# A change to a kernel

A Trainium2 kernel in raw Bass. Each change is traced through the code before it is run; then its result is given, and at the end why.

## The inputs

The reference program's inputs, by name, type and shape:

~~~text
L0_attn_hidden_states: float32 [4, 1024, 256]
L0_attn_q_w: float32 [256, 2048]
L0_attn_k_w: float32 [256, 2048]
L0_attn_v_w: float32 [256, 2048]
L0_attn_q_conv_w: float32 [2048, 4]
L0_attn_k_conv_w: float32 [2048, 4]
L0_attn_v_conv_w: float32 [2048, 4]
L0_attn_f_w1: float32 [256, 128]
L0_attn_f_w2: float32 [128, 2048]
L0_attn_b_w: float32 [256, 16]
L0_attn_A_log: float32 [16]
L0_attn_dt_bias: float32 [2048]
L0_attn_g_w1: float32 [256, 128]
L0_attn_g_w2: float32 [128, 2048]
L0_attn_g_b2: float32 [2048]
L0_attn_o_norm_w: float32 [128]
L0_attn_o_w: float32 [2048, 256]
L0_ffn_Wr: float32 [16, 256]
L0_ffn_bias: float32 [16]
L0_ffn_Wg: float32 [16, 256, 128]
L0_ffn_Wu: float32 [16, 256, 128]
L0_ffn_Wd: float32 [16, 128, 256]
L0_ffn_sWg: float32 [256, 128]
L0_ffn_sWu: float32 [256, 128]
L0_ffn_sWd: float32 [128, 256]
~~~

## The kernel

This version passes the check below. Parts that the changes do not touch are left out, as marked.

~~~python
from contextlib import ExitStack
import numpy as np
import concourse.bass as bass
from concourse import mybir
FP = mybir.dt.float32
U32 = mybir.dt.uint32
ALU = mybir.AluOpType
ACT = mybir.ActivationFunctionType
B, T, D = 4, 1024, 256
H, DK = 16, 128
P = 128
KT = D // P
NCH = T // P
TAPS = 4
HALO = TAPS - 1
W = P + HALO
LEVELS = 7
HALF = P // 2
PRIMED = 1
E = 16
I = 128
EPS_NORM, EPS_L2, EPS_TOPK, EPS_LN = 1e-5, 1e-6, 1e-9, 1e-5
def build(nc, a, out):
    ctx = ExitStack()
    with ctx:
        def sb(name, shape, dt=FP):
            return ctx.enter_context(nc.sbuf_tensor(name, shape, dt))
        def ps(name):
            return ctx.enter_context(nc.psum_tensor(name, [P, 512], FP))
        def sem(name):
            return ctx.enter_context(nc.semaphore(name))
        def sems(name, n):
            return [sem(f"{name}{k}") for k in range(n)]
        XT = KT * (NCH + 1) * B * W
        XF = NCH * B * P
# ... lines 36 to 52 left out
        ident = sb("ident", [P, P])
# ... lines 54 to 61 left out
        FQ = sb("FQ", [P, 2, B, P])
        KR = sb("KR", [P, B, P])
        PB = sb("PB", [P, B * (P - 1)])
        NT = sb("NT", [P, LEVELS, B, P])
        XL = sb("XL", [P, LEVELS, B, P])
        TM = sb("TM", [P, B, P])
        TT = sb("TT", [P, B, P])
        AT = sb("AT", [P, B, P])
        R = sb("R", [P, B, P])
        U = sb("U", [P, B, P])
        KRt = sb("KRt", [P, B, P])
        S = sb("S", [P, B, P])
        gt = sb("gt", [P, B, P])
        G = sb("G", [P, B, P])
# ... lines 76 to 107 left out
        pj = ctx.enter_context(nc.psum_tensor("pj", [P, 2, 2, 512], FP))
        b4, b5, b6, b7 = ps("b4"), ps("b5"), ps("b6"), ps("b7")
        pair = [pj[:, n].rearrange("p a (x w) -> p (a x) w", x=2) for n in range(2)]
        xnat = pre[:].rearrange("p a b n -> p (a b n)").rearrange("p (b n) -> p b n", b=B)
# ... lines 112 to 114 left out
        sums_qk = pj[:, 0, 0, 0:2 * B].rearrange("p (x b) -> p x b", x=2)
        def quad(bank):
            return bank[:, 0:512].rearrange("p (b n) -> p b n", b=B)
        def halves(ap, n):
            v = ap.rearrange("p b (m two n) -> p b m two n", two=2, n=n)
            return v[:, :, :, 0, :], v[:, :, :, 1, :]
        def part(bank, lo, n):
            return bank[:, lo:lo + B * HALF].rearrange("p (b m n) -> p b m n", b=B, n=n)
        s_const = sem("s_const")
        s_chain = {k: sem(f"s_chain_{k}") for k in ("pool", "dve", "act")}
        s_ld = sem("s_ld")
        s_xin, s_xtr, s_xcp, s_xtc, s_xfm, s_xfc = (sem(n) for n in ("s_xin", "s_xtr", "s_xcp", "s_xtc", "s_xfm", "s_xfc"))
        s_bm, s_bc, s_apm = sem("s_bm"), sem("s_bc"), sem("s_apm")
        w_loaded = sems("w_loaded", 5)
        proj_done = sems("proj_done", 5)
# ... lines 130 to 132 left out
        silu_done = sems("silu_done", 3)
        sq_done = sems("sq_done", 2)
        sums_done, sums_read, inv_done, nxt1, nxt_done, cur_done = (
            sem(n) for n in ("sums_done", "sums_read", "inv_done", "nxt1", "nxt_done", "cur_done"))
        f_abs, f_relu, f_exp, f_ln, f_w1, f_sub, f_add, f_sum, d_exp, d_done, gate_done = (
            sem(n) for n in ("f_abs", "f_relu", "f_exp", "f_ln", "f_w1", "f_sub", "f_add", "f_sum", "d_exp", "d_done", "gate_done"))
        init_done, tt_init, diag_done, vt_done, at_init, vp_done = (
            sem(n) for n in ("init_done", "tt_init", "diag_done", "vt_done", "at_init", "vp_done"))
        x_mm, x_done, t_mm, t_add, kr_init = (sem(n) for n in ("x_mm", "x_done", "t_mm", "t_add", "kr_init"))
        lvl_mm = sem("lvl_mm")
        blk_done = sem("blk_done")
        lvl_upd = sem("lvl_upd")
        kk_done = sem("kk_done")
        qk_done = sem("qk_done")
        tt_mm = sem("tt_mm")
        tt_add = sem("tt_add")
        krt_mm, krt_done, y_mm, r_done, u_mm, u_done, o_mm, s_mm, s_done = (
            sem(n) for n in ("krt_mm", "krt_done", "y_mm", "r_done", "u_mm", "u_done", "o_mm", "s_mm", "s_done"))
        g_done, o2_done, osum_mm, ms_done, ms_eps, ms_pow, r_ready, out_mm, acc_done = (
            sem(n) for n in ("g_done", "o2_done", "osum_mm", "ms_done", "ms_eps", "ms_pow", "r_ready", "out_mm", "acc_done"))
        m_w = sem("m_w")
        (m_x, m_y, m_st, m_ag, m_ep, m_rs, m_x1, m_tr, m_xT, m_lg, m_lb, m_mx, m_nm, m_ex, m_de, m_rc, m_pr, m_tp, m_ti, m_tf,
         m_ts, m_te, m_tr2, m_tw, m_s0, m_s1, m_we, m_seed, m_fin, m_s2, m_st2, m_ag2, m_ep2, m_rs2, m_yo, m_out) = (
            sem(n) for n in ("m_x m_y m_st m_ag m_ep m_rs m_x1 m_tr m_xT m_lg m_lb m_mx m_nm m_ex m_de m_rc m_pr m_tp m_ti m_tf "
                             "m_ts m_te m_tr2 m_tw m_s0 m_s1 m_we m_seed m_fin m_s2 m_st2 m_ag2 m_ep2 m_rs2 m_yo m_out").split())
        gu_mm, silu_e, h_e, ht_mm, ht_e, dn_mm = (sem(n) for n in ("gu_mm", "silu_e", "h_e", "ht_mm", "ht_e", "dn_mm"))
        def wait(eng, s, value):
            if isinstance(value, int) and value <= 0:
                return
            eng.wait_ge(s, value)
        def upto(l, i, first=0):
            return i * (LEVELS - first) + (l - first + 1)
        def over_quads(eng, stage_a, body):
            stage_a(0, 0, 0)
            with eng.Fori(0, H) as h:
                with eng.Fori(0, NCH - 1) as c:
                    body(h * NCH + c, h, c, h, c + 1)
                body(h * NCH + (NCH - 1), h, NCH - 1, h + 1, 0)
        def bcast(ap, shape):
            return ap.to_broadcast(shape)
        block = ctx.enter_context(nc.Block())
        names = ("q", "k", "v")
        @block.sync
        def _(sp):
            for s in (o_mm, r_ready, acc_done, s_done, o2_done, osum_mm, s_bm, s_xcp, s_xfc, s_bc, m_seed, m_s2, m_out,
                      h_e, ht_e, ht_mm):
                sp.sem_inc(s, PRIMED)
            n = 0
            for dst, src in (
                (convw[:, 0, 0:H], a["q_conv_w"].rearrange("(h p) t -> p h t", p=P)),
                (convw[:, 1, 0:H], a["k_conv_w"].rearrange("(h p) t -> p h t", p=P)),
# ... lines 184 to 194 left out
            ):
                sp.dma_start(dst, src, allow_slow_non_contiguous=True).then_inc(s_ld, 16)
                n += 1
            def weights(h, prev):
                for x, name in enumerate(("q_w", "k_w", "v_w")):
                    wait(sp, proj_done[x], prev)
                    sp.dma_start(wqkv[:, x], a[name].rearrange("(k p) (h n) -> p k h n", p=P, n=DK)[:, :, h, :]
                                 ).then_inc(w_loaded[x], 16)
                for x, (dst, name) in enumerate(((wf2, "f_w2"), (wg2, "g_w2"))):
                    wait(sp, proj_done[3 + x], prev)
                    sp.dma_start(dst[:], a[name].rearrange("p (h n) -> p h n", n=DK)[:, h, :]).then_inc(w_loaded[3 + x], 16)
# ... lines 206 to 226 left out
            def store(g):
                sp.wait_ge(m_yo, (g + 1) * B)
                sp.dma_start(odst[:, g], yo).then_inc(m_out, 16)
# ... lines 230 to 236 left out
        def _(pool):
            cnt = [0]
            def link(ins):
                cnt[0] += 1
                ins.then_inc(s_chain["pool"], 1)
                pool.wait_ge(s_chain["pool"], cnt[0])
# ... lines 243 to 261 left out
            def stage_a(j, h, c):
                pool.wait_ge(f_w1, j + 1)
                nc.gpsimd.tensor_tensor(fsp[:, 3], fsp[:, 1], fsp[:, 3], ALU.subtract).then_inc(f_sub, 1)
                pool.wait_ge(f_relu, j + 1)
                pool.wait_ge(f_sub, j + 1)
                nc.gpsimd.tensor_tensor(fsp[:, 3], fsp[:, 3], fsp[:, 0], ALU.add).then_inc(f_add, 1)
                pool.wait_ge(f_add, j + 1)
                pool.wait_ge(f_ln, j + 1)
                nc.gpsimd.tensor_tensor(fsp[:, 3], fsp[:, 3], fsp[:, 2], ALU.add).then_inc(f_sum, 1)
            def stage_a_cols(j, h, c):
                pool.wait_ge(sums_read, j + 1)
                nc.gpsimd.tensor_tensor(sinv[:], ssum[:], mhalf[:, 0:2 * B].rearrange("p (x b) -> p x b", x=2), ALU.pow
                                        ).then_inc(inv_done, 1)
                pool.wait_ge(inv_done, j + 1)
                wait(pool, cur_done, j)
                nc.gpsimd.tensor_tensor(nxt[:, 0], sinv[:, 1], beta[:, h, c, :], ALU.mult).then_inc(nxt1, 1)
                nc.gpsimd.tensor_tensor(nxt[:, 3], sinv[:, 0], sinv[:, 0], ALU.mult)
                nc.gpsimd.tensor_copy(nxt[:, 2], sinv[:, 0])
                pool.wait_ge(nxt1, j + 1)
                nc.gpsimd.tensor_tensor(nxt[:, 1], nxt[:, 0], sinv[:, 1], ALU.mult).then_inc(nxt_done, 1)
            def stage_a_keep(j, h, c):
                pool.wait_ge(d_exp, j + 1)
                nc.gpsimd.tensor_tensor(qkd[:, 3, :, 0], qkd[:, 3, :, 0], bcast(keep[:, bass.ds(c, 1)], [P, B]), ALU.mult
                                        ).then_inc(d_done, 1)
            def prologue(j, h, c):
                pool.wait_ge(s_bc, PRIMED + NCH)
                stage_a(j, h, c)
                stage_a_keep(j, h, c)
                stage_a_cols(j, h, c)
# ... lines 291 to 293 left out
            def blocks(l):
                if l == 0:
                    return qkd[:, 3].rearrange("p b n -> p (b n)")
                return PB[:, off[l - 1]:off[l]]
            def body(i, h, c, hn, cn):
                pool.wait_ge(silu_done[1], i + 1)
                pool.wait_ge(o_mm, PRIMED + i)
                pool.wait_ge(d_done, i + 1)
                nc.gpsimd.tensor_tensor(FQ[:, 0], qkd[:, 1], qkd[:, 3], ALU.mult)
                pool.wait_ge(silu_done[0], i + 1)
                nc.gpsimd.tensor_tensor(FQ[:, 1], qkd[:, 0], qkd[:, 3], ALU.mult).then_inc(init_done, 1)
                for l in range(LEVELS):
                    n = 1 << l
                    pl = blocks(l).rearrange("p (m two) -> p m two", two=2)
                    if l:
                        pool.wait_ge(blk_done, upto(l - 1, i))
                    nc.gpsimd.tensor_tensor(blocks(l + 1), pl[:, :, 0], pl[:, :, 1], ALU.mult).then_inc(blk_done, 1)
                    pool.wait_ge(lvl_mm, upto(l, i))
                    if l == 0:
                        pool.wait_ge(init_done, i + 1)
                    else:
                        pool.wait_ge(lvl_upd, upto(l - 1, i))
                    kl, _ = halves(KR[:], n)
                    kl = kl.rearrange("p b m n -> p (b m) n")
                    nc.gpsimd.tensor_tensor(kl, kl, bcast(pl[:, :, 1:2], [P, B * HALF // n, n]), ALU.mult)
                    fr = FQ[:].rearrange("p x b (m two n) -> p x (b m) two n", two=2, n=n)[:, :, :, 1, :]
                    nc.gpsimd.tensor_tensor(fr, fr, bcast(pl[:, :, 0:1].unsqueeze(1), [P, 2, B * HALF // n, n]), ALU.mult
                                            ).then_inc(lvl_upd, 1)
                    if l == 1:
                        stage_a(i + 1, hn, cn)
                    if l == 3:
                        stage_a_keep(i + 1, hn, cn)
                stage_a_cols(i + 1, hn, cn)
                pool.wait_ge(ms_eps, i + 1)
                nc.gpsimd.tensor_tensor(rr[:, 1], rr[:, 0], mhalf[:, 0:B], ALU.pow).then_inc(ms_pow, 1)
                pool.wait_ge(ms_pow, i + 1)
                nc.gpsimd.tensor_tensor(rr[:, 2], rr[:, 1], cur[:, 2], ALU.mult).then_inc(r_ready, 1)
# ... lines 331 to 337 left out
        def _(act):
# ... lines 339 to 344 left out
            nc.scalar.mul(negA[:, 0:H], negA[:, 0:H], -1.0).then_inc(s_chain["act"], 1)
            nc.scalar.copy(wrT[:], b4[:, 64:64 + KT * E].rearrange("p (k e) -> p k e", k=KT)).then_inc(s_chain["act"], 1)
            nc.scalar.mul(ow[:], ow[:], onw[:]).then_inc(s_chain["act"], 1)
            act.wait_ge(s_chain["act"], 4)
            with act.Fori(0, NCH) as c:
                act.wait_ge(s_xtr, c + 1)
                act.wait_ge(s_bm, PRIMED + c)
                nc.scalar.copy(xs, pj[:, 0].rearrange("p a n -> p (a n)")).then_inc(s_xcp, 1)
                act.wait_ge(s_xfm, c + 1)
                nc.scalar.copy(xf[:, c], b5[:])
                nc.scalar.copy(xg[:, c], b6[:]).then_inc(s_xfc, 1)
                act.wait_ge(s_bm, PRIMED + c + 1)
                nc.scalar.activation(beta[:, 0:H, c, :].rearrange("p h b -> p b h"),
                                     b7[:, 0:B * H].rearrange("p (b h) -> p b h", b=B), ACT.Sigmoid).then_inc(s_bc, 1)
            def tap(x, j, h):
                act.wait_ge(proj_done[x], j + 1)
                if x == 2:
                    act.wait_ge(silu_done[0], j + 1)
                elif x == 0:
                    wait(act, silu_done[2], j)
                else:
                    wait(act, silu_done[1], j)
                nc.scalar.activation(pre[:, x % 2], pair[x % 2][:, :, 0:P], ACT.Copy, scale=convw[:, x, h, 0:1]
                                     ).then_inc(tap_done[x], 1)
            def silu(x, j):
                act.wait_ge(conv_done[x], j + 1)
                wait(act, init_done, j)
                wait(act, vt_done, j)
                nc.scalar.activation(qkd[:, x], pre[:, x % 2], ACT.Silu).then_inc(silu_done[x], 1)
            def square(x, j):
                act.wait_ge(silu_done[x], j + 1)
                wait(act, sums_done, j)
                if x == 0:
                    wait(act, osum_mm, PRIMED + j - 1)
                nc.scalar.activation(sq[:, x], qkd[:, x], ACT.Square).then_inc(sq_done[x], 1)
            def f_start(j, h):
                act.wait_ge(proj_done[3], j + 1)
                wait(act, f_sum, j)
                f = quad(bank_f)
                nc.scalar.activation(fsp[:, 1], f, ACT.Abs, bias=dtb[:, bass.ds(h, 1)]).then_inc(f_abs, 1)
                nc.scalar.activation(fsp[:, 0], f, ACT.Relu, bias=dtb[:, bass.ds(h, 1)]).then_inc(f_relu, 1)
            def f_e(j):
                act.wait_ge(f_abs, j + 1)
                nc.scalar.activation(fsp[:, 1], fsp[:, 1], ACT.Exp, scale=-1.0).then_inc(f_exp, 1)
            def f_l(j):
                act.wait_ge(f_exp, j + 1)
                nc.scalar.activation(fsp[:, 2], fsp[:, 1], ACT.Ln, bias=1.0).then_inc(f_ln, 1)
            def f_d(j, h):
                act.wait_ge(f_sum, j + 1)
                wait(act, lvl_upd, upto(0, j - 1))
                wait(act, blk_done, upto(0, j - 1))
                nc.scalar.activation(qkd[:, 3], fsp[:, 3], ACT.Exp, scale=negA[:, bass.ds(h, 1)]).then_inc(d_exp, 1)
            def gate(j, h):
                act.wait_ge(proj_done[4], j + 1)
                wait(act, g_done, j)
                nc.scalar.activation(gt[:], quad(bank_g), ACT.Tanh, bias=gb2h[:, bass.ds(h, 1)], scale=0.5).then_inc(gate_done, 1)
            def prologue(j, h, c):
                f_start(j, h)
                f_e(j)
                f_l(j)
                tap(0, j, h)
                f_d(j, h)
                tap(1, j, h)
                silu(0, j)
                square(0, j)
                tap(2, j, h)
                silu(1, j)
                square(1, j)
                silu(2, j)
                gate(j, h)
            def body(i, h, c, hn, cn):
                j = i + 1
                f_start(j, hn)
                f_e(j)
                f_l(j)
                tap(0, j, hn)
                f_d(j, hn)
                tap(1, j, hn)
                silu(0, j)
                square(0, j)
                silu(1, j)
                square(1, j)
                act.wait_ge(krt_mm, i + 1)
                nc.scalar.copy(KRt[:], quad(b4)).then_inc(krt_done, 1)
                tap(2, j, hn)
                silu(2, j)
                act.wait_ge(u_mm, i + 1)
                nc.scalar.copy(U[:], quad(b5)).then_inc(u_done, 1)
                act.wait_ge(g_done, i + 1)
                act.wait_ge(sums_done, j + 1)
                nc.scalar.activation(sq[:, 0], quad(b6), ACT.Square).then_inc(o2_done, 1)
                gate(j, hn)
            over_quads(act, prologue, body)
            with act.Fori(0, NCH) as g:
                act.wait_ge(m_tr, g + 1)
                nc.scalar.copy(x1T, pj[:, 0].rearrange("p a n -> p (a n)").rearrange("p (k n) -> p k n", k=KT)).then_inc(m_xT, 1)
                act.wait_ge(m_nm, g + 1)
                for b in range(B):
                    nc.scalar.activation(logit[:, b], logit[:, b], ACT.Exp, bias=nmax[:, b:b + 1],
                                         accum_out=den[:, 0, b:b + 1]).then_inc(m_ex, 1)
# ... lines 445 to 448 left out
                with act.Fori(0, E // 2) as e2:
                    for s in range(2):
# ... lines 451 to 454 left out
                        act.wait_ge(ht_mm, PRIMED + n + 1)
                        nc.scalar.copy(hT[s], quad(b4)).then_inc(ht_e, 1)
                act.wait_ge(ht_mm, PRIMED + n0 + E + 1)
                nc.scalar.copy(hT[0], quad(b4)).then_inc(ht_e, 1)
        @block.vector
        def _(dve):
            with dve.Fori(0, NCH) as c:
# ... lines 462 to 466 left out
                ins.then_inc(s_xtc, 1)
            def conv(x, j, h, taps=range(1, TAPS)):
                src = pair[x % 2]
                for t in taps:
                    if t == 1:
                        dve.wait_ge(tap_done[x], j + 1)
                    else:
                        dve.wait_ge(conv_step[x], 2 * j + t - 1)
                    nc.vector.scalar_tensor_tensor(
                        pre[:, x % 2], src[:, :, t:t + P], convw[:, x, h, t:t + 1], pre[:, x % 2], ALU.mult, ALU.add
                    ).then_inc(conv_done[x] if t == HALO else conv_step[x], 1)
            def f_low(j):
                dve.wait_ge(f_exp, j + 1)
                wait(dve, d_exp, j)
                nc.vector.tensor_scalar(fsp[:, 3], fsp[:, 1], 1.0, 1.0, ALU.add, ALU.subtract).then_inc(f_w1, 1)
            def sums(j):
                dve.wait_ge(sums_done, j + 1)
                wait(dve, nxt_done, j)
                nc.vector.tensor_scalar(ssum[:, 1], sums_qk[:, 1], EPS_L2, None, ALU.add)
                nc.vector.tensor_scalar(ssum[:, 0], sums_qk[:, 0], EPS_L2, float(DK), ALU.add, ALU.mult).then_inc(sums_read, 1)
            def prologue(j, h, c):
                f_low(j)
                conv(0, j, h)
                conv(1, j, h)
                conv(2, j, h)
                sums(j)
            def body(i, h, c, hn, cn):
                j = i + 1
                def level(l):
                    n = 1 << l
                    pp = quad(b4).rearrange("p b (x m n) -> p b x m n", x=2, n=n)
                    mk = bcast(mask[:, l].rearrange("p (m n) -> p m n", n=n).unsqueeze(1), [P, B, HALF // n, n])
                    dve.wait_ge(lvl_mm, upto(l, i))
                    if l == 0:
                        dve.wait_ge(at_init, i + 1)
                    else:
                        dve.wait_ge(qk_done, upto(l - 1, i))
                    _, right = halves(NT[:, l], n)
                    nc.vector.tensor_tensor(right, pp[:, :, 0], mk, ALU.mult).then_inc(kk_done, 1)
                    _, right = halves(AT[:], n)
                    nc.vector.copy_predicated(right, mk.bitcast(U32), pp[:, :, 1]).then_inc(qk_done, 1)
                def x_scale(l):
                    n = 1 << l
                    dve.wait_ge(x_mm, upto(l, i))
                    left, _ = halves(XL[:, l], n)
                    nc.vector.tensor_tensor(left, part(b5, 0, n),
                                            bcast(cur[:, 1].unsqueeze(2).unsqueeze(3), [P, B, HALF // n, n]),
                                            ALU.mult).then_inc(x_done, 1)
                def add_t(l):
                    n = 1 << l
                    dve.wait_ge(t_mm, i * (LEVELS - 1) + l + 1)
                    if l == 0:
                        dve.wait_ge(tt_init, i + 1)
                    else:
                        dve.wait_ge(t_add, i * (LEVELS - 1) + l)
                    left, _ = halves(TM[:], n)
                    nc.vector.tensor_tensor(left, left, part(b6, 0, n), ALU.add).then_inc(t_add, 1)
                def add_tt(l):
                    n = 1 << l
                    dve.wait_ge(tt_mm, upto(l, i))
                    if l:
                        dve.wait_ge(tt_add, upto(l - 1, i))
                    _, right = halves(TT[:], n)
                    nc.vector.tensor_tensor(right, right, part(b7, 0, n), ALU.add).then_inc(tt_add, 1)
                dve.wait_ge(o_mm, PRIMED + i)
                dve.wait_ge(silu_done[1], i + 1)
                nc.vector.tensor_copy(KR[:], qkd[:, 1]).then_inc(kr_init, 1)
                nc.vector.tensor_copy(TM[:], bcast(ident[:].unsqueeze(1), [P, B, P]))
                nc.vector.tensor_copy(TT[:], bcast(ident[:].unsqueeze(1), [P, B, P])).then_inc(tt_init, 1)
                dve.wait_ge(nxt_done, i + 1)
                dve.wait_ge(r_ready, PRIMED + i)
                nc.vector.tensor_copy(cur[:, 0], nxt[:, 0])
                nc.vector.tensor_scalar(cur[:, 1], nxt[:, 1], -1.0, None, ALU.mult)
                nc.vector.tensor_scalar(cur[:, 2], nxt[:, 2], 0.5, None, ALU.mult)
                nc.vector.tensor_scalar(cur[:, 3], nxt[:, 3], 1.0 / DK, None, ALU.mult).then_inc(cur_done, 1)
                dve.wait_ge(diag_done, i + 1)
                nc.vector.tensor_tensor(AT[:], quad(b7), bcast(ident[:].unsqueeze(1), [P, B, P]), ALU.mult).then_inc(at_init, 1)
                dve.wait_ge(vt_done, i + 1)
                dve.wait_ge(cur_done, i + 1)
                nc.vector.tensor_tensor(R[:], quad(b5), bcast(cur[:, 0].unsqueeze(2), [P, B, P]), ALU.mult).then_inc(vp_done, 1)
                level(0)
                level(1)
                x_scale(0)
                f_low(j)
                add_t(0)
                level(2)
                add_tt(0)
                x_scale(1)
                add_t(1)
                level(3)
                add_tt(1)
                conv(0, j, hn, (1,))
                x_scale(2)
                conv(0, j, hn, (2,))
                add_t(2)
                level(4)
                add_tt(2)
                conv(0, j, hn, (3,))
                x_scale(3)
                add_t(3)
                level(5)
                add_tt(3)
                conv(1, j, hn, (1,))
                x_scale(4)
                conv(1, j, hn, (2,))
                add_t(4)
                level(6)
                add_tt(4)
                conv(1, j, hn, (3,))
                x_scale(5)
                add_t(5)
                add_tt(5)
                conv(2, j, hn, (1,))
                x_scale(6)
                conv(2, j, hn, (2,))
                dve.wait_ge(y_mm, i + 1)
                dve.wait_ge(vp_done, i + 1)
                for b in range(B):
                    ins = nc.vector.scalar_tensor_tensor(R[:, b], quad(b4)[:, b], cur[:, 1, b:b + 1], R[:, b], ALU.mult, ALU.add)
                ins.then_inc(r_done, 1)
                add_tt(6)
                conv(2, j, hn, (3,))
                sums(j)
                dve.wait_ge(o_mm, PRIMED + i + 1)
                dve.wait_ge(gate_done, i + 1)
                nc.vector.scalar_tensor_tensor(G[:], gt[:], 1.0, quad(b6), ALU.add, ALU.mult).then_inc(g_done, 1)
                dve.wait_ge(s_mm, i + 1)
                dve.wait_ge(lvl_upd, upto(6, i))
                dve.wait_ge(blk_done, upto(6, i))
                p128 = PB[:, B * (P - 2):B * (P - 1)]
                for b in range(B):
                    ins = nc.vector.scalar_tensor_tensor(S[:, b], S[:, b], p128[:, b:b + 1], quad(b7)[:, b], ALU.mult, ALU.add)
                ins.then_inc(s_done, 1)
                dve.wait_ge(osum_mm, PRIMED + i + 1)
                nc.vector.tensor_tensor(rr[:, 0], b5[:, 0:B], cur[:, 3], ALU.mult).then_inc(ms_done, 1)
                dve.wait_ge(ms_done, i + 1)
                nc.vector.tensor_scalar(rr[:, 0], rr[:, 0], EPS_NORM, None, ALU.add).then_inc(ms_eps, 1)
                dve.wait_ge(out_mm, i + 1)
                dve.wait_ge(r_ready, PRIMED + i + 1)
                for b in range(B):
                    bank = (b4, b6)[b // 2]
                    o = acc[:, c, b, :]
                    ins = nc.vector.scalar_tensor_tensor(o, bank[:, (b % 2) * D:(b % 2 + 1) * D], rr[:, 2, b:b + 1], o,
                                                         ALU.mult, ALU.add)
                    if b % 2:
                        ins.then_inc(acc_done, 1)
            dve.wait_ge(s_const, 1)
            over_quads(dve, prologue, body)
            def carry_wait():
                nc.vector.memset(scrap[:], 0.0)
            def normed(src, dst, st, ag, ep, rs, done, g):
                for b in range(B):
                    nc.vector.bn_stats(stats[:, b], src[:, b]).then_inc(st, 1)
                dve.wait_ge(st, B * (g + 1))
                carry_wait()
                for b in range(B):
                    nc.vector.bn_aggr(mv[:, b], stats[:, b]).then_inc(ag, 1)
                dve.wait_ge(ag, B * (g + 1))
                nc.vector.tensor_scalar(rstd[:], mv[:, :, 1], EPS_LN, None, ALU.add).then_inc(ep, 1)
                dve.wait_ge(rs, g + 1)
                for b in range(B):
                    nc.vector.tensor_scalar(dst[:, b], src[:, b], mv[:, b, 0:1], rstd[:, b:b + 1], ALU.subtract, ALU.mult
                                            ).then_inc(done, 1)
            with dve.Fori(0, NCH) as g:
                dve.wait_ge(m_x, 16 * (g + 1))
                dve.wait_ge(m_seed, PRIMED + g)
                dve.wait_ge(acc_done, PRIMED + 2 * H * NCH)
                nc.vector.tensor_tensor(x1[:], xn[:], acc[:, g], ALU.add).then_inc(m_y, 1)
                dve.wait_ge(m_y, g + 1)
                normed(x1, x1, m_st, m_ag, m_ep, m_rs, m_x1, g)
                dve.wait_ge(m_lg, g + 1)
                nc.vector.tensor_tensor(logit, b4[:, 0:B * E].rearrange("p (b e) -> p b e", b=B),
                                        bcast(rbias[:].unsqueeze(1), [P, B, E]), ALU.add).then_inc(m_lb, 1)
                dve.wait_ge(m_lb, g + 1)
                nc.vector.reduce_max(nmax[:], logit, mybir.AxisListType.X).then_inc(m_mx, 1)
# ... lines 642 to 645 left out
                dve.wait_ge(m_rc, g + 1)
                nc.vector.tensor_tensor(logit, logit, bcast(den[:, 1].unsqueeze(2), [P, B, E]), ALU.mult).then_inc(m_pr, 1)
                dve.wait_ge(m_pr, g + 1)
                carry_wait()
# ... lines 650 to 656 left out
                nc.vector.tensor_copy(topf, topi).then_inc(m_tf, 1)
                nc.vector.tensor_tensor(tsum[:], top[:, :, 0], top[:, :, 1], ALU.add).then_inc(m_ts, 1)
                dve.wait_ge(m_ts, g + 1)
                nc.vector.tensor_scalar(tsum[:], tsum[:], EPS_TOPK, None, ALU.add).then_inc(m_te, 1)
                dve.wait_ge(m_te, g + 1)
                nc.vector.reciprocal(tsum[:], tsum[:]).then_inc(m_tr2, 1)
                dve.wait_ge(m_tr2, g + 1)
                nc.vector.tensor_tensor(tw[:], top[:, :, 0:2], bcast(tsum[:].unsqueeze(2), [P, B, 2]), ALU.mult).then_inc(m_tw, 1)
                dve.wait_ge(m_tw, g + 1)
                dve.wait_ge(m_tf, g + 1)
# ... lines 667 to 671 left out
                dve.wait_ge(m_s1, B * (g + 1))
                nc.vector.tensor_tensor(wexp[:, 0:E].rearrange("p e b -> p b e"), wsel[:, 0], wsel[:, 1], ALU.add).then_inc(m_we, 1)
                dve.wait_ge(m_we, g + 1)
                n0 = g * (E + 1)
# ... lines 676 to 699 left out
        def _(pe):
            def mm(o, l, r, start=True, stop=True, **kw):
                return nc.tensor.matmul(o, l, r, start=start, stop=stop, **kw)
            pe.wait_ge(s_ld, 16 * 13)
# ... lines 704 to 730 left out
            pe.wait_ge(s_chain["act"], 4)
            def proj(x, j, h, c, part_of=(0, 1)):
                pe.wait_ge(w_loaded[x], 16 * h + 16)
                if 0 not in part_of:
                    pass
                elif x == 0:
                    wait(pe, sums_read, j)
                elif x == 1:
                    pe.wait_ge(f_relu, j + 1)
                elif x == 2:
                    pe.wait_ge(conv_done[0], j + 1)
                for half in part_of:
                    for k in range(KT):
                        ins = mm(pair[x % 2][:, 2 * half:2 * half + 2, 0:W], wqkv[:, x, k], xT[:, k, c, 2 * half:2 * half + 2, :],
                                 start=(k == 0), stop=(k == KT - 1))
                if 1 in part_of:
                    ins.then_inc(proj_done[x], 1)
            def proj_f(j, h, c):
                pe.wait_ge(w_loaded[3], 16 * h + 16)
                wait(pe, gate_done, j)
                mm(bank_f, wf2[:], xf[:, c]).then_inc(proj_done[3], 1)
            def proj_g(j, h, c):
                pe.wait_ge(w_loaded[4], 16 * h + 16)
                pe.wait_ge(conv_done[1], j + 1)
                mm(bank_g, wg2[:], xg[:, c]).then_inc(proj_done[4], 1)
            def sums(j):
                pe.wait_ge(conv_done[2], j + 1)
                for x in range(2):
                    pe.wait_ge(sq_done[x], j + 1)
                    for b in range(B):
                        ins = mm(sums_qk[:, x, b:b + 1], sq[:, x, b], ones[:])
                ins.then_inc(sums_done, 1)
            def prologue(j, h, c):
                proj_f(j, h, c)
                proj(0, j, h, c)
                proj(1, j, h, c)
                proj(2, j, h, c)
                proj_g(j, h, c)
                sums(j)
            def body(i, h, c, hn, cn):
                j = i + 1
                def level(l):
                    n = 1 << l
                    if l == 0:
                        pe.wait_ge(init_done, i + 1)
                        pe.wait_ge(kr_init, i + 1)
                        pe.wait_ge(acc_done, PRIMED + 2 * i)
                    else:
                        pe.wait_ge(lvl_upd, upto(l - 1, i))
                        pe.wait_ge(qk_done, upto(l - 1, i))
                    right = FQ[:].rearrange("p x b (m two n) -> p x b m two n", two=2, n=n)[:, :, :, :, 1, :]
                    for b in range(B):
                        ins = mm(quad(b4)[:, b], KR[:, b], right[:, :, b])
                    ins.then_inc(lvl_mm, 1)
                def x_(l):
                    n = 1 << l
                    pe.wait_ge(kk_done, upto(l, i))
                    if l == 0:
                        pe.wait_ge(tt_init, i + 1)
                        pe.wait_ge(vp_done, i + 1)
                    else:
                        pe.wait_ge(t_add, i * (LEVELS - 1) + l)
                    left, _ = halves(TM[:], n)
                    for b in range(B):
                        ins = mm(part(b5, 0, n)[:, b], NT[:, l, b], left[:, b])
                    ins.then_inc(x_mm, 1)
                def t_(l):
                    n = 1 << l
                    pe.wait_ge(x_done, upto(l, i))
                    if l == 0:
                        pe.wait_ge(acc_done, PRIMED + 2 * i)
                    else:
                        pe.wait_ge(tt_add, upto(l - 1, i))
                    left, _ = halves(XL[:, l], n)
                    for b in range(B):
                        ins = mm(part(b6, 0, n)[:, b], TT[:, b], left[:, b])
                    ins.then_inc(t_mm, 1)
                def tt_(l):
                    n = 1 << l
                    pe.wait_ge(x_done, upto(l, i))
                    if l == 0:
                        pe.wait_ge(at_init, i + 1)
                    else:
                        pe.wait_ge(tt_add, upto(l - 1, i))
                    _, right = halves(TT[:], n)
                    for b in range(B):
                        ins = mm(part(b7, 0, n)[:, b], XL[:, l, b], right[:, b])
                    ins.then_inc(tt_mm, 1)
                pe.wait_ge(s_done, PRIMED + i)
                pe.wait_ge(silu_done[2], i + 1)
                for b in range(B):
                    ins = mm(quad(b7)[:, b], qkd[:, 1, b], qkd[:, 0, b])
                ins.then_inc(diag_done, 1)
                pe.wait_ge(r_ready, PRIMED + i)
                for b in range(B):
                    ins = nc.tensor.transpose(quad(b5)[:, b], qkd[:, 2, b], ident[:])
                ins.then_inc(vt_done, 1)
                level(0)
                proj_f(j, hn, cn)
                level(1)
                x_(0)
                proj(0, j, hn, cn, (0,))
                t_(0)
                level(2)
                tt_(0)
                x_(1)
                proj(0, j, hn, cn, (1,))
                t_(1)
                level(3)
                tt_(1)
                x_(2)
                proj(1, j, hn, cn, (0,))
                t_(2)
                level(4)
                tt_(2)
                x_(3)
                proj(1, j, hn, cn, (1,))
                t_(3)
                level(5)
                tt_(3)
                x_(4)
                proj(2, j, hn, cn, (0,))
                t_(4)
                level(6)
                tt_(4)
                x_(5)
                pe.wait_ge(lvl_upd, upto(6, i))
                pe.wait_ge(qk_done, upto(6, i))
                for b in range(B):
                    ins = nc.tensor.transpose(quad(b4)[:, b], KR[:, b], ident[:])
                ins.then_inc(krt_mm, 1)
                proj(2, j, hn, cn, (1,))
                t_(5)
                tt_(5)
                x_(6)
                pe.wait_ge(krt_done, i + 1)
                for b in range(B):
                    ins = mm(quad(b4)[:, b], FQ[:, 0, b], S[:, b])
                ins.then_inc(y_mm, 1)
                tt_(6)
                sums(j)
                pe.wait_ge(tt_add, upto(6, i))
                pe.wait_ge(r_done, i + 1)
                for b in range(B):
                    ins = mm(quad(b5)[:, b], TT[:, b], R[:, b])
                ins.then_inc(u_mm, 1)
                for b in range(B):
                    mm(quad(b6)[:, b], S[:, b], FQ[:, 1, b], start=(b == 0), stop=False, skip_group_check=True)
                proj_g(j, hn, cn)
                pe.wait_ge(u_done, i + 1)
                for b in range(B):
                    ins = mm(quad(b6)[:, b], U[:, b], AT[:, b], start=False, stop=(b == B - 1), skip_group_check=True)
                ins.then_inc(o_mm, 1)
                for b in range(B):
                    ins = mm(quad(b7)[:, b], KRt[:, b], U[:, b])
                ins.then_inc(s_mm, 1)
                pe.wait_ge(o2_done, PRIMED + i + 1)
                for b in range(B):
                    ins = mm(b5[:, b:b + 1], sq[:, 0, b], ones[:])
                ins.then_inc(osum_mm, 1)
                pe.wait_ge(g_done, i + 1)
                for b in range(B):
                    ins = mm((b4, b6)[b // 2][:, (b % 2) * D:(b % 2 + 1) * D], G[:, b], ow[:, h, :])
                ins.then_inc(out_mm, 1)
            over_quads(pe, prologue, body)
            pe.wait_ge(m_w, 16 * 10)
            with pe.Fori(0, NCH) as g:
                pe.wait_ge(m_x1, B * (g + 1))
                for k in range(KT):
                    for b in range(B):
                        ins = nc.tensor.transpose(pj[:, 0, k, b * P:(b + 1) * P], x1[:, b, k * P:(k + 1) * P], ident[:])
                ins.then_inc(m_tr, 1)
                pe.wait_ge(m_s2, PRIMED + g)
                for half in range(2):
                    ins = mm((b5, b6)[half][:], ident[:], x1[:, 2 * half:2 * half + 2].rearrange("p b n -> p (b n)"),
                             start=True, stop=False, skip_group_check=True)
                ins.then_inc(m_seed, 1)
                pe.wait_ge(m_xT, g + 1)
                pe.wait_ge(ht_e, PRIMED + (E + 1) * g)
                for b in range(B):
                    for k in range(KT):
                        ins = mm(b4[:, b * E:(b + 1) * E], x1T[:, k, b * P:(b + 1) * P], wrT[:, k], start=(k == 0), stop=(k == KT - 1))
                ins.then_inc(m_lg, 1)
                def transpose_h(s, n):
                    pe.wait_ge(h_e, PRIMED + n + 1)
                    pe.wait_ge(ht_e, PRIMED + n)
                    for b in range(B):
                        ins = nc.tensor.transpose(quad(b4)[:, b], hw[s][:, b], ident[:])
                    ins.then_inc(ht_mm, 1)
                def down(e, s, n, last, done):
                    pe.wait_ge(ht_e, PRIMED + n + 1)
                    for b in range(B):
                        ins = mm((b5, b6)[b // 2][:, (b % 2) * D:(b % 2 + 1) * D], hT[s][:, b], wdn[:, e, :],
                                 start=False, stop=last, skip_group_check=True)
                    ins.then_inc(done, 1)
# ... lines 926 to 945 left out
NAMES = {"x": "L0_attn_hidden_states"}
# ... lines 947 to 950 left out
def kernel(**inputs):
# ... lines 952 to 955 left out
    for short, name in NAMES.items():
        v = np.ascontiguousarray(inputs[name])
        arrays[f"in_{name}"] = v
        aps[short] = nc.dram_tensor(f"in_{name}", v.shape, mybir.dt.from_np(v.dtype), kind="ExternalInput").ap()
    out = nc.dram_tensor("out", (B, T, D), FP, kind="ExternalOutput").ap()
# ... lines 961 to 964 left out
~~~

## The check

Each version is built for the chip and then run in the instruction-level simulator with its race detector on. The run must end, and the outputs must be finite and agree with the reference within bounds. A version can fail by a data race, a semaphore race, a deadlock, NaN or inf, wrong values, a read of memory that it has not written, or a refusal by the build. The simulator fills memory that was never written with NaN and refuses most reads of bytes that still belong to an earlier tile.

## Change 1, to the kernel above

~~~diff
--- before.py
+++ after.py
@@ -145,7 +145,7 @@
         kk_done = sem("kk_done")
         qk_done = sem("qk_done")
         tt_mm = sem("tt_mm")
-        tt_add = sem("tt_add")
+        tt_ready = sem("tt_ready")
         krt_mm, krt_done, y_mm, r_done, u_mm, u_done, o_mm, s_mm, s_done = (
             sem(n) for n in ("krt_mm", "krt_done", "y_mm", "r_done", "u_mm", "u_done", "o_mm", "s_mm", "s_done"))
         g_done, o2_done, osum_mm, ms_done, ms_eps, ms_pow, r_ready, out_mm, acc_done = (
@@ -160,8 +160,8 @@
             if isinstance(value, int) and value <= 0:
                 return
             eng.wait_ge(s, value)
-        def upto(l, i, first=0):
-            return i * (LEVELS - first) + (l - first + 1)
+        def upto(l, i, first=0, last=LEVELS - 1):
+            return i * (last - first + 1) + (l - first + 1)
         def over_quads(eng, stage_a, body):
             stage_a(0, 0, 0)
             with eng.Fori(0, H) as h:
@@ -414,19 +414,28 @@
                 gate(j, h)
             def body(i, h, c, hn, cn):
                 j = i + 1
+                def tt(l):
+                    act.wait_ge(tt_mm, upto(l, i))
+                    nc.scalar.copy(TT[:], quad(b7)).then_inc(tt_ready, 1)
                 f_start(j, hn)
+                tt(0)
                 f_e(j)
+                tt(1)
                 f_l(j)
                 tap(0, j, hn)
+                tt(2)
                 f_d(j, hn)
+                tt(3)
                 tap(1, j, hn)
                 silu(0, j)
+                tt(4)
                 square(0, j)
+                tt(5)
                 silu(1, j)
                 square(1, j)
+                tap(2, j, hn)
                 act.wait_ge(krt_mm, i + 1)
                 nc.scalar.copy(KRt[:], quad(b4)).then_inc(krt_done, 1)
-                tap(2, j, hn)
                 silu(2, j)
                 act.wait_ge(u_mm, i + 1)
                 nc.scalar.copy(U[:], quad(b5)).then_inc(u_done, 1)
@@ -509,30 +518,31 @@
                     n = 1 << l
                     dve.wait_ge(x_mm, upto(l, i))
                     left, _ = halves(XL[:, l], n)
-                    nc.vector.tensor_tensor(left, part(b5, 0, n),
+                    src = halves(quad(b5), n)[0] if l == 0 else part(b5, 0, n)
+                    nc.vector.tensor_tensor(left, src,
                                             bcast(cur[:, 1].unsqueeze(2).unsqueeze(3), [P, B, HALF // n, n]),
                                             ALU.mult).then_inc(x_done, 1)
                 def add_t(l):
                     n = 1 << l
-                    dve.wait_ge(t_mm, i * (LEVELS - 1) + l + 1)
+                    left, _ = halves(TM[:], n)
                     if l == 0:
+                        dve.wait_ge(x_done, upto(0, i))
                         dve.wait_ge(tt_init, i + 1)
+                        new, _ = halves(XL[:, 0], n)
                     else:
-                        dve.wait_ge(t_add, i * (LEVELS - 1) + l)
-                    left, _ = halves(TM[:], n)
-                    nc.vector.tensor_tensor(left, left, part(b6, 0, n), ALU.add).then_inc(t_add, 1)
-                def add_tt(l):
-                    n = 1 << l
-                    dve.wait_ge(tt_mm, upto(l, i))
-                    if l:
-                        dve.wait_ge(tt_add, upto(l - 1, i))
-                    _, right = halves(TT[:], n)
-                    nc.vector.tensor_tensor(right, right, part(b7, 0, n), ALU.add).then_inc(tt_add, 1)
+                        dve.wait_ge(t_mm, upto(l, i, 1, LEVELS - 2))
+                        dve.wait_ge(t_add, upto(l - 1, i, 0, LEVELS - 2))
+                        new = part(b6, 0, n)
+                    nc.vector.tensor_tensor(left, left, new, ALU.add).then_inc(t_add, 1)
+                def add_tt():
+                    dve.wait_ge(tt_mm, upto(6, i))
+                    dve.wait_ge(tt_ready, upto(5, i))
+                    _, right = halves(TT[:], HALF)
+                    nc.vector.tensor_tensor(right, right, part(b7, 0, HALF), ALU.add).then_inc(tt_ready, 1)
                 dve.wait_ge(o_mm, PRIMED + i)
                 dve.wait_ge(silu_done[1], i + 1)
                 nc.vector.tensor_copy(KR[:], qkd[:, 1]).then_inc(kr_init, 1)
-                nc.vector.tensor_copy(TM[:], bcast(ident[:].unsqueeze(1), [P, B, P]))
-                nc.vector.tensor_copy(TT[:], bcast(ident[:].unsqueeze(1), [P, B, P])).then_inc(tt_init, 1)
+                nc.vector.tensor_copy(TM[:], bcast(ident[:].unsqueeze(1), [P, B, P])).then_inc(tt_init, 1)
                 dve.wait_ge(nxt_done, i + 1)
                 dve.wait_ge(r_ready, PRIMED + i)
                 nc.vector.tensor_copy(cur[:, 0], nxt[:, 0])
@@ -547,44 +557,38 @@
                 level(0)
                 level(1)
                 x_scale(0)
+                add_t(0)
                 f_low(j)
-                add_t(0)
-                level(2)
-                add_tt(0)
                 x_scale(1)
                 add_t(1)
-                level(3)
-                add_tt(1)
+                level(2)
                 conv(0, j, hn, (1,))
                 x_scale(2)
+                level(3)
+                add_t(2)
                 conv(0, j, hn, (2,))
-                add_t(2)
+                x_scale(3)
+                conv(0, j, hn, (3,))
+                add_t(3)
                 level(4)
-                add_tt(2)
-                conv(0, j, hn, (3,))
-                x_scale(3)
-                add_t(3)
-                level(5)
-                add_tt(3)
                 conv(1, j, hn, (1,))
                 x_scale(4)
+                level(5)
+                add_t(4)
                 conv(1, j, hn, (2,))
-                add_t(4)
+                x_scale(5)
                 level(6)
-                add_tt(4)
+                add_t(5)
                 conv(1, j, hn, (3,))
-                x_scale(5)
-                add_t(5)
-                add_tt(5)
+                x_scale(6)
                 conv(2, j, hn, (1,))
-                x_scale(6)
+                add_tt()
                 conv(2, j, hn, (2,))
                 dve.wait_ge(y_mm, i + 1)
                 dve.wait_ge(vp_done, i + 1)
                 for b in range(B):
                     ins = nc.vector.scalar_tensor_tensor(R[:, b], quad(b4)[:, b], cur[:, 1, b:b + 1], R[:, b], ALU.mult, ALU.add)
                 ins.then_inc(r_done, 1)
-                add_tt(6)
                 conv(2, j, hn, (3,))
                 sums(j)
                 dve.wait_ge(o_mm, PRIMED + i + 1)
@@ -786,35 +790,39 @@
                     n = 1 << l
                     pe.wait_ge(kk_done, upto(l, i))
                     if l == 0:
-                        pe.wait_ge(tt_init, i + 1)
                         pe.wait_ge(vp_done, i + 1)
+                        for b in range(B):
+                            ins = nc.tensor.transpose(quad(b5)[:, b], NT[:, 0, b], ident[:])
                     else:
-                        pe.wait_ge(t_add, i * (LEVELS - 1) + l)
-                    left, _ = halves(TM[:], n)
-                    for b in range(B):
-                        ins = mm(part(b5, 0, n)[:, b], NT[:, l, b], left[:, b])
+                        pe.wait_ge(t_add, upto(l - 1, i, 0, LEVELS - 2))
+                        left, _ = halves(TM[:], n)
+                        for b in range(B):
+                            ins = mm(part(b5, 0, n)[:, b], NT[:, l, b], left[:, b])
                     ins.then_inc(x_mm, 1)
                 def t_(l):
                     n = 1 << l
                     pe.wait_ge(x_done, upto(l, i))
-                    if l == 0:
-                        pe.wait_ge(acc_done, PRIMED + 2 * i)
-                    else:
-                        pe.wait_ge(tt_add, upto(l - 1, i))
+                    if l == 1:
+                        pe.wait_ge(acc_done, PRIMED + 2 * i + 1)
+                    pe.wait_ge(tt_ready, upto(l - 1, i))
                     left, _ = halves(XL[:, l], n)
                     for b in range(B):
                         ins = mm(part(b6, 0, n)[:, b], TT[:, b], left[:, b])
                     ins.then_inc(t_mm, 1)
                 def tt_(l):
-                    n = 1 << l
-                    pe.wait_ge(x_done, upto(l, i))
                     if l == 0:
                         pe.wait_ge(at_init, i + 1)
                     else:
-                        pe.wait_ge(tt_add, upto(l - 1, i))
-                    _, right = halves(TT[:], n)
-                    for b in range(B):
-                        ins = mm(part(b7, 0, n)[:, b], XL[:, l, b], right[:, b])
+                        pe.wait_ge(tt_ready, upto(l - 1, i))
+                    if l < LEVELS - 1:
+                        pe.wait_ge(t_add, upto(l, i, 0, LEVELS - 2))
+                        for b in range(B):
+                            ins = nc.tensor.transpose(quad(b7)[:, b], TM[:, b], ident[:])
+                    else:
+                        pe.wait_ge(x_done, upto(l, i))
+                        _, right = halves(TT[:], 1 << l)
+                        for b in range(B):
+                            ins = mm(part(b7, 0, 1 << l)[:, b], XL[:, l, b], right[:, b])
                     ins.then_inc(tt_mm, 1)
                 pe.wait_ge(s_done, PRIMED + i)
                 pe.wait_ge(silu_done[2], i + 1)
@@ -830,46 +838,45 @@
                 level(1)
                 x_(0)
                 proj(0, j, hn, cn, (0,))
-                t_(0)
-                level(2)
                 tt_(0)
                 x_(1)
                 proj(0, j, hn, cn, (1,))
                 t_(1)
-                level(3)
+                level(2)
                 tt_(1)
                 x_(2)
+                level(3)
+                t_(2)
                 proj(1, j, hn, cn, (0,))
-                t_(2)
-                level(4)
                 tt_(2)
                 x_(3)
                 proj(1, j, hn, cn, (1,))
                 t_(3)
-                level(5)
+                level(4)
                 tt_(3)
                 x_(4)
+                level(5)
+                t_(4)
                 proj(2, j, hn, cn, (0,))
-                t_(4)
-                level(6)
                 tt_(4)
                 x_(5)
+                level(6)
+                t_(5)
+                proj(2, j, hn, cn, (1,))
+                tt_(5)
+                x_(6)
                 pe.wait_ge(lvl_upd, upto(6, i))
                 pe.wait_ge(qk_done, upto(6, i))
                 for b in range(B):
                     ins = nc.tensor.transpose(quad(b4)[:, b], KR[:, b], ident[:])
                 ins.then_inc(krt_mm, 1)
-                proj(2, j, hn, cn, (1,))
-                t_(5)
-                tt_(5)
-                x_(6)
+                tt_(6)
                 pe.wait_ge(krt_done, i + 1)
                 for b in range(B):
                     ins = mm(quad(b4)[:, b], FQ[:, 0, b], S[:, b])
                 ins.then_inc(y_mm, 1)
-                tt_(6)
                 sums(j)
-                pe.wait_ge(tt_add, upto(6, i))
+                pe.wait_ge(tt_ready, upto(6, i))
                 pe.wait_ge(r_done, i + 1)
                 for b in range(B):
                     ins = mm(quad(b5)[:, b], TT[:, b], R[:, b])
~~~

### Trace

1. The diff in order.
 - `tt_add` is renamed `tt_ready`.
 - `upto` gains `last`.
 - ACT gets `tt(l)` for l = 0..5, copying bank b7 into TT. `tap(2)` moves ahead of the `krt_mm` wait.
 - DVE `x_scale(0)` reads every second column of b5. `add_t(0)` adds XL[:,0] instead of b6. `add_t(l≥1)` uses a new `t_mm` count. `add_tt` runs only for level 6. The TT identity copy goes. The order of calls changes.
 - PE `x_(0)` becomes transposes of NT[:,0] into all of b5. `t_(0)` disappears. `t_(1)` waits on `acc_done` at a new value. `tt_(0..5)` become transposes of TM into b7. `tt_(6)` stays a matmul. Calls are reordered, with the KR transpose after `x_(6)`.

2. Rename and counts. Every printed use of `tt_add` becomes `tt_ready`. Default `upto(l, i)` is 7i+l+1. `tt_ready` gets six increments from ACT and one from DVE per body, so 7 fits. `upto(l, i, 0, LEVELS - 2)` is 6i+l+1, and `t_add` gets six increments (l = 0..5). `upto(l, i, 1, LEVELS - 2)` is 5i+l, and `t_mm` gets five (l = 1..5): body 0 gives 1..5, body 1 gives 6..10. All agree.

3. Do two engines incrementing `tt_ready` make a wait ambiguous? DVE's increment follows `dve.wait_ge(tt_ready, upto(5, i))`. ACT's first increment of body i+1 needs `tt_mm` from PE's `tt_(0)`, which follows PE's `pe.wait_ge(tt_ready, upto(6, i))`. The increments form one ordered chain.

4. ACT order in body 0 (i = 0, j = 1). `tt(0)` needs `tt_mm` ≥ 1, from `tt_(0)`, which waits for `at_init` ≥ 1 and `t_add` ≥ 1. DVE's `add_t(0)` stands before `f_low(j)`, and `f_low` waits for `f_exp`, which ACT issues after `tt(0)`. Would the old order have stuck? It no longer matters: `add_t(0)` waits only for `x_done` ≥ 1 and `tt_init` ≥ 1, both DVE's own earlier work. No cycle through `f_low`.

5. Level 0 arithmetic. The old product was NT[:,0] transposed times the identity's left columns. The new one transposes NT[:,0] whole and takes the left columns by `halves(quad(b5), n)[0]`, which is [P, B, 64, 1], as is `left`. NT was already read whole as a stationary operand, so its bytes are not newly read (its clearing is not printed). With TT the identity, the old `t_(0)` returned XL itself, so `add_t(0)` adding XL[:,0] is equal. b5 is free by `pe.wait_ge(vp_done, i + 1)`.

6. TT contents. TM after `add_t(l)` is T, and TT was its transpose, so copying a transpose of TM through b7 gives the same matrix. First writer of TT in a body is now ACT's `tt(0)`, a full tile. First reader is `t_(1)`, waiting `tt_ready` ≥ 7i+1, so the missing identity copy leaves nothing unwritten.

7. b7 and TT reuse. `tt_(l)` waits `tt_ready` for l-1, so ACT has finished reading b7. ACT overwrites TT only after `tt_mm(l)`, and PE issued `t_(l)` ahead of `tt_(l)`. The Trainium skill states that matmuls start and complete in program order, so the read of TT by `t_(l)` is over. Both engines touch b7 only alternately. ScalarE may read PSUM and write SBUF, so the copy is legal.

8. b6. Old `t_(0)` was its first writer in a body and had `pe.wait_ge(acc_done, PRIMED + 2 * i)`. The new first writer is `t_(1)`, with
 `if l == 1: pe.wait_ge(acc_done, PRIMED + 2 * i + 1)`.
 Can that value be there? Writers of `acc_done`: the sync engine's `sp.sem_inc(s, PRIMED)`, one; and DVE's closing loop, `if b % 2: ins.then_inc(acc_done, 1)`, at b = 1 and b = 3, so two per body. Before body i's closing loop the value is 1+2i. The final `dve.wait_ge(acc_done, PRIMED + 2 * H * NCH)` agrees: 1 plus two for each of 128 bodies.
 Body 0: value 1, wait asks 2. Body 5: value 11, asks 12. The extra count can come only from b = 1 of the same body.

9. Does that increment depend on `t_(1)`? DVE's closing loop follows `dve.wait_ge(out_mm, i + 1)`. PE issues `out_mm` at the end of the body, far after `t_(1)` in its own stream. DVE is also held earlier: `add_t(1)` waits `t_mm` ≥ 1, which `t_(1)` increments. So PE waits for DVE's closing loop of body 0, and DVE waits for PE's `t_(1)`.
 Could the prologue supply the count? The prologues of PE, ACT, DVE and Pool hold no `acc_done` increment. Could later code? It is behind the same loop. Some lines are left out, but an unseen increment would contradict the counts used by `level(0)`, which waits `PRIMED + 2 * i` to know that b4 is free.

10. Does anything fail before PE stands at `t_(1)` in body 0? PE does diag, vt, `level(0)`, `proj_f`, `level(1)`, `x_(0)`, `proj(0, (0,))`, `tt_(0)`, `x_(1)`, `proj(0, (1,))`. `x_(1)` waits `kk_done` ≥ 2 and `t_add` ≥ 1, and both arrive by step 4. Its overwrite of b5 follows `x_done(0)` through `add_t(0)`'s wait. No unordered access shows there. ACT reaches `tt(1)` and stops for `tt_mm` ≥ 2. Pool passes level 1, enters `stage_a` and stops for `f_ln`, which ACT's `f_l` would give after `tt(1)`. All four compute engines then stand still.

11. Remaining places, as if that wait passed. `f_l` after `tt(1)` needs PE's `tt_(1)`, which comes after `level(2)`. That level needs `lvl_upd(1)`, issued by Pool before `stage_a`, so there is no cycle. `f_d` after `tt(2)` precedes Pool's `stage_a_keep` at level 3, and `level(4)` needs from Pool only `lvl_upd(3)`, issued earlier. `tap(2)` before the `KRt` copy needs `proj(2, (1,))`, now ahead of the KR transpose on PE. DVE's `conv(2, (1,))` stands before `add_tt()` and needs that tap only. `add_tt` waits `tt_mm` for level 6, which PE gives before `y_mm`. These orders close.

12. Weighing. The only fault found is the `acc_done` threshold in `t_(1)`: one higher than the count reachable before the end of the same body. It is certain on every schedule and hits the first body, before outputs exist. Nothing earlier looks like a race or a refused operand. Forecast: PE and DVE wait on each other in body 0, with ACT and Pool behind them, and the run never ends.

Verdict before the run: it deadlocks (chance of passing: 3 in 100).

### Result

The version deadlocked.

~~~text
DeadlockException: Deadlock detected!
simulate(): machine quiescent with 10 timeline(s) still parked — deadlock:
  Core 0: PE waits for DVE, DVE waits for PE.
  The program has branches, so an instruction said to be still to come may never run.
  Core 0: PE is stuck at I-1862 (EventSemaphore, just before kernel.py:706): acc_done (Sem190) is 1 and must be >= 2. DVE I-1192 (TensorScalarPtr, kernel.py:613) would add 1, but comes 82 instructions after I-2615, where DVE is stuck; 3 more instructions would add to it.
  Core 0: DVE is stuck at I-2615 (FusedRegOps, just before kernel.py:536): t_mm (Sem163) is 0 and must be >= 1. PE I-1866 (Matmult, kernel.py:706) would add 1, but comes 4 instructions after I-1862, where PE is stuck; 9 more instructions would add to it.
  Core 0: PL is stuck at I-312 (TensorTensor, kernel.py:270): f_ln (Sem147) is 1 and must be >= 2. ACT I-619 (Activation, kernel.py:391) would add 1, but comes 2 instructions after I-617, where ACT is stuck; 1 more instruction would add to it.
  Core 0: ACT is stuck at I-617 (TensorCopy, kernel.py:419): tt_mm (Sem171) is 1 and must be >= 2. PE I-1834 (Matmult, ke
~~~

## Trying a fix

Steps 8 and 9 found this. PE's I-1862 wants acc_done at 2 and reads 1, while DVE's I-2615 wants t_mm at 1 and reads 0. The last ACT line is cut. The threshold alone must return to PRIMED + 2 * i; no other acc_done wait is wrong.

~~~diff
--- before.py
+++ after.py
@@ -804,5 +804,5 @@
                     pe.wait_ge(x_done, upto(l, i))
                     if l == 1:
-                        pe.wait_ge(acc_done, PRIMED + 2 * i + 1)
+                        pe.wait_ge(acc_done, PRIMED + 2 * i)
                     pe.wait_ge(tt_ready, upto(l - 1, i))
                     left, _ = halves(XL[:, l], n)
~~~

The lower count is reached once body i-1 has made both increments, so the last reads of b4 and b6 are over and t_(1) can start. level(0) waits for the same count, so no new cycle arises. The remaining risk is a fault that the stop hid: the transposes through b7, the reordered levels, or the moved tap(2). Their waits and orders close when followed through the body; only the left-out lines stay uncertain. Chance of passing: 91 in 100.

The patched version passed the check.

The run confirms that the wait at `PRIMED + 2 * i` lets every body finish, and that the transposes through b7 and the new order hold in this check; the patched version was not run on a chip. The patch cures the fault and gives up nothing of the change. The forecast's "once body i-1 has made both increments" does not fit body 0, where `sp.sem_inc(s, PRIMED)` alone supplies the count.

## Why change 1 failed

The rule is that a wait may not ask for a count produced only after it in an order that the waiter itself holds up. It comes from the code and the message.

Before the change, `t_(0)` was the first writer of b6 and asked `PRIMED + 2 * i`, the count left by the previous body's closing reads of b4 and b6, or in body 0 by the priming. `level(0)` asks the same and stands earlier in PE's stream.

A chip would hang as well: the Trainium skill's page on debugging hangs names an unsatisfiable set of semaphore waits as a cause.

The trace in hindsight. The forecast was right. Steps 8 and 9 decided it, and steps 9 and 10 placed all four compute engines where the message shows them.

The patched version differs from the failing one only in this wait, so its pass settles the orders of step 11 and the level 0 and TT arithmetic of steps 5 and 6 for the simulator. Step 5's clearing of NT rested on left-out lines, and step 9 allowed for unseen increments.

To carry over. When a wait moves or its threshold changes, count what the semaphore can reach at that point, priming included, in the first body and in a later one, and check that no increment it needs depends on work behind that wait.
